# A change to a kernel

A Trainium2 kernel in raw Bass. Each change is traced through the code before it is run; then its result is given, and at the end why.

## The inputs

From the reference program:

~~~python
kernel_name = 'mk_gnn_preln_d2_gnn_r64_96c50f'
~~~

The reference program's inputs, by name, type and shape:

~~~text
x: float32 [50000, 128]
src: int32 [12500]
dst: int32 [12500]
edge_attr_128: float32 [12500, 128]
edge_weight1: float32 [12500, 1]
L0_gnn_W_in: float32 [128, 128]
L0_gnn_b_in: float32 [128]
L0_gnn_Wq: float32 [2, 128, 128]
L0_gnn_bq: float32 [2, 128]
L0_gnn_Wk: float32 [2, 128, 128]
L0_gnn_bk: float32 [2, 128]
L0_gnn_Wv: float32 [2, 128, 128]
L0_gnn_bv: float32 [2, 128]
L0_gnn_We: float32 [2, 1, 128]
L0_gnn_Wskip: float32 [2, 128, 128]
L0_gnn_bskip: float32 [2, 128]
L0_gnn_Wbeta: float32 [2, 384, 1]
L0_gnn_bn_gamma: float32 [2, 128]
L0_gnn_bn_beta: float32 [2, 128]
L1_gnn_u: float32 [64, 128]
L1_gnn_W1a: float32 [256, 256]
L1_gnn_b1a: float32 [256]
L1_gnn_W1b: float32 [256, 128]
L1_gnn_b1b: float32 [128]
L1_gnn_W2a: float32 [384, 256]
L1_gnn_b2a: float32 [256]
L1_gnn_W2b: float32 [256, 128]
L1_gnn_b2b: float32 [128]
~~~

## The kernel

This version passes the check below. Parts that the changes do not touch are left out, as marked.

~~~python
from collections import namedtuple
from contextlib import ExitStack, contextmanager
import concourse.bass as bass
from concourse import mybir
ALU = mybir.AluOpType
ACT = mybir.ActivationFunctionType
F32 = mybir.dt.float32
I32 = mybir.dt.int32
NODES, EDGES, D, HEADS, LAYERS = 50000, 12500, 128, 4, 2
HD = D // HEADS
TILE, TILES = 125, 4
CH = TILE * TILES
NCHUNK, ECHUNK = NODES // CH, EDGES // CH
# ... lines 14 to 16 left out
MAPW = 16
# ... lines 18 to 21 left out
def made(k):
    return k + AHEAD + 1
def pipeline(eng, n, unroll, stages, peel=0):
    head = max(lag for lag, _ in stages) + peel
    turns = (n - head) // unroll
    def peeled(t):
        for lag, stage in stages:
            if 0 <= t - lag < n:
                stage(t - lag, (t - lag) % unroll, (t - lag) // unroll)
    for t in range(head):
        peeled(t)
    with eng.Fori(0, turns) as i:
        for s in range(unroll):
            for lag, stage in stages:
                d = head + s - lag
                stage(unroll * i + d, d % unroll, i + d // unroll)
    for t in range(head + unroll * turns, n + head - peel):
        peeled(t)
@contextmanager
def phase(nc, name):
    sems, begin = [], []
    def sem(n, at=0):
        sems.append(nc.alloc_semaphore(f"{name}_{n}"))
# ... lines 45 to 62 left out
def hold(sp, seen, sem, value):
    sp.wait_ge(sem, value)
    sp.sem_inc(seen, 1)
def rows_of(table, row0):
    return table[bass.ds(row0, CH), :].rearrange("(p j) f -> p (j f)", j=TILES)
def cols_of(table, col0):
    return table[:, bass.ds(col0, CH)]
def move_rows(eng, out, in_, sem, n=16):
    eng.dma_start(out[0:SPLIT], in_[0:SPLIT]).then_inc(sem, n)
    eng.dma_start(out[SPLIT:TILE], in_[SPLIT:TILE]).then_inc(sem, n)
def flat(buf, q):
    return buf[:, q].rearrange("p j f -> p (j f)")
# ... lines 75 to 80 left out
def prepare(nc, a, w, scratch):
    with phase(nc, "prep") as ph, nc.Block() as block:
        loaded, ones_made, pool_made = ph.count("loaded"), ph.count("ones_made"), ph.count("pool_made")
# ... lines 84 to 100 left out
        ps = ph.ps("small")
# ... lines 102 to 229 left out
def to_rows(pe, ps, t, ident, ordered, sem):
    for j in range(TILES):
        last = pe.transpose(ps[0:TILE, j * D:(j + 1) * D], tile_cols(t, j, ordered), ident[:])
    last.then_inc(sem, 1)
def dense_first(nc, a, w, scratch):
    U = 4
    with phase(nc, "first") as ph:
        x = ph.sb("x", [TILE, U, TILES, D])
        xn = ph.sb("xn", [TILE, 2, TILES, D])
# ... lines 239 to 241 left out
        rstd = ph.sb("rstd", [TILE, 2, TILES])
        nb = ph.sb("nb", [TILE, 2, TILES])
        h0 = ph.sb("h0", [128, 2, CH])
        h1 = ph.sb("h1", [128, U, CH])
        sig = ph.sb("sig", [128, 2, CH])
# ... lines 247 to 249 left out
        psX = [ph.ps(f"psX{s}") for s in range(2)]
        psZ = [ph.ps(f"psZ{s}") for s in range(2)]
        x_loaded = ph.loaded("x_loaded", U)
        h1_stored, y_stored = ph.stored("h1_stored", U), ph.stored("y_stored", U)
        names = "stats seen aggr eps rstd nb xn xT h0 w_in h1 xz sig y ystats".split()
        m = Group(**{n: ph.stage(n + "_made") for n in names})
        with nc.Block() as block:
            @block.sync
            def _(sp):
# ... lines 259 to 262 left out
                def store_h(k, q, r):
                    hold(sp, ph.seen, m.h1, made(k))
                    sp.dma_start(cols_of(scratch.hT, k * CH), h1[:, q]).then_inc(h1_stored[q], 16)
                def store_y(k, q, r):
# ... lines 267 to 273 left out
            def _(dve):
                def stats(k, q, r):
# ... lines 276 to 278 left out
                def aggr(k, q, r):
# ... lines 280 to 282 left out
                def bias(k, q, r):
# ... lines 284 to 286 left out
                def make_h1(k, q, r):
# ... lines 288 to 291 left out
                def make_y(k, q, r):
# ... lines 293 to 297 left out
                def ystats(k, q, r):
# ... lines 299 to 302 left out
            def _(pool):
                def make_rstd(k, q, r):
# ... lines 305 to 311 left out
            def _(pe):
                def turn(k, q, r):
# ... lines 314 to 320 left out
                def skip(k, q, r):
# ... lines 322 to 327 left out
            def _(act):
                def make_xn(k, q, r):
# ... lines 330 to 336 left out
                def make_sig(k, q, r):
                    act.wait_ge(m.xz, made(k))
                    act.wait_ge(m.y, made(k - 2))
                    act.activation(sig[:, q % 2], psZ[q % 2][:, 0:CH], ACT.Sigmoid, bias=w.gate_b[:, 0:1]).then_inc(m.sig, 1)
                pipeline(act, NCHUNK, U, [(0, make_xn), (1, make_h0), (4, make_sig)])
def batch_norm_params(nc, w, l):
    with phase(nc, f"bn{l}") as ph, nc.Block() as block:
# ... lines 344 to 350 left out
        def _(dve):
# ... lines 352 to 371 left out
            after(dve.tensor_tensor(tmp[:, 6:7], tmp[:, 1:2], w.bn[:, 0:1], ALU.mult))
            after(dve.tensor_tensor(w.bn[:, 1:2], w.beta[:, l:l + 1], tmp[:, 6:7], ALU.subtract))
# ... lines 374 to 377 left out
def dense_second(nc, a, w, scratch):
    U = 4
    with phase(nc, "second") as ph:
        yin = ph.sb("yin", [128, U, CH])
        hin = ph.sb("hin", [128, U, CH])
        act1 = ph.sb("act1", [128, 2, CH])
        h2 = ph.sb("h2", [128, U, CH])
        rows = ph.sb("rows", [TILE, U, TILES, D])
        sig = ph.sb("sig", [128, 2, CH])
        y = ph.sb("y", [128, U, CH])
        psR = [ph.ps(f"psR{s}") for s in range(2)]
# ... lines 389 to 396 stand in the diff
            def _(sp):
                ph.start(sp)
                def load(k, q, r):
                    hold(sp, ph.seen, m.bn, made(k - U))
# ... lines 401 to 409 stand in the diff
                    sp.dma_start(dst[0:SPLIT], flat(rows, q)[0:SPLIT]).then_inc(rows_stored[q], 16)
                    sp.dma_start(dst[SPLIT:TILE], flat(rows, q)[SPLIT:TILE]).then_inc(rows_stored2[q], 16)
# ... lines 412 to 419 stand in the diff
            def _(act):
                def bn(k, q, r):
                    act.wait_ge(y_loaded[q], 16 * r + 16)
                    act.wait_ge(m.h2, made(k - 2))
                    act.activation(act1[:, q % 2], yin[:, q], ACT.Relu, bias=w.bn[:, 1:2], scale=w.bn[:, 0:1]).then_inc(m.bn, 1)
                def make_rows(k, q, r):
                    act.wait_ge(m.turned, made(k))
                    act.wait_ge(rows_stored[q], 16 * r + 16)
                    act.wait_ge(rows_stored2[q], 16 * r + 16)
                    act.copy(flat(rows, q), psR[q % 2][0:TILE]).then_inc(m.rows, 1)
                def make_sig(k, q, r):
# ... lines 431 to 443 stand in the diff
                    dve.wait_ge(m.sig, made(k))
                    dve.wait_ge(m.ystats, made(k - U))
                    dve.wait_ge(y_stored[q], 16 * r + 16)
                    dve.scalar_tensor_tensor(out=y[:, q], in0=psX[q % 2][:, 0:CH], scalar=w.bskip[:, 1:2],
                                             in1=sig[:, q % 2], op0=ALU.add, op1=ALU.mult).then_inc(m.y, 1)
# ... lines 449 to 474 stand in the diff
        st = ph.sb("st", [TILE, 4, TILES, 6])
        mv = ph.sb("mv", [TILE, 4, TILES, 2])
        ve = ph.sb("ve", [TILE, 4, TILES])
        rstd = ph.sb("rstd", [TILE, 4, TILES])
        nb = ph.sb("nb", [TILE, 4, TILES])
        g = ph.sb("g", [128, 2, CH])
        hid = ph.sb("hid", [128, 2, 2, CH])
        o = ph.sb("o", [TILE, 4, TILES, D])
# ... lines 483 to 492 stand in the diff
            def _(sp):
                ph.start(sp)
                def load(k, q, r):
# ... lines 496 to 506 stand in the diff
                    dst = rows_of(scratch.x1, k * CH)
                    sp.dma_start(dst[0:SPLIT], flat(x1, q)[0:SPLIT]).then_inc(x1_stored[q], 16)
                    sp.dma_start(dst[SPLIT:TILE], flat(x1, q)[SPLIT:TILE]).then_inc(x1_stored2[q], 16)
                def store_o(k, q, r):
                    q4 = q % 4
                    hold(sp, ph.seen, m.o, made(k))
# ... lines 513 to 519 stand in the diff
                for q in range(4):
                    for sems in (o_stored, o_stored2):
                        sp.wait_ge(sems[q], 16 + 16 * len(range(q, NCHUNK, 4)))
            @block.scalar
            def _(act):
# ... lines 525 to 531 stand in the diff
                    act.wait_ge(m.xT, made(k - 2))
                    norm_relu(act, xn[:, q % 2], x1[:, q], rstd[:, q % 4], nb[:, q % 4], m.xn)
                def make_g(k, q, r):
                    act.wait_ge(m.xT, made(k))
                    act.wait_ge(m.hidden, made(k - 2))
                    act.activation(g[:, q % 2], psT[q % 2][:, 0:CH], ACT.Identity).then_inc(m.g, 1)
                def make_hid0(k, q, r):
# ... lines 539 to 547 stand in the diff
                    pool.tensor_tensor(ve[:, q % 4], mv[:, q % 4, :, 1], w.eps[0:TILE, 0:TILES], ALU.add).then_inc(m.eps, 1)
                    pool.wait_ge(m.eps, made(k))
                    pool.tensor_tensor(rstd[:, q % 4], ve[:, q % 4], w.power[0:TILE, 0:TILES], ALU.pow).then_inc(m.rstd, 1)
                def add_bias(k, q, r):
# ... lines 552 to 574 stand in the diff
                    norm_stats(dve, x1[:, q], st[:, q % 4], m.stats)
                def aggr(k, q, r):
                    dve.wait_ge(m.stats, made(k))
                    dve.wait_ge(m.xn, made(k - 4))
                    norm_aggr(dve, st[:, q % 4], mv[:, q % 4], m.seen, m.aggr)
                def bias(k, q, r):
                    dve.wait_ge(m.rstd, made(k))
                    dve.wait_ge(m.xn, made(k - 4))
                    norm_bias(dve, nb[:, q % 4], mv[:, q % 4], rstd[:, q % 4], m.nb)
                def make_hid1(k, q, r):
                    dve.wait_ge(m.hidden, made(k))
                    dve.wait_ge(m.o_ps, made(k - 2))
                    dve.tensor_scalar(hid[:, q % 2, 1], psH[1][:, 0:CH], w.b2u[:, 1:2], 0.0, ALU.add, ALU.max).then_inc(m.hid1, 1)
                def make_o(k, q, r):
                    q4, r4 = q % 4, 2 * r + q // 4
                    dve.wait_ge(m.o_ps, made(k))
                    dve.wait_ge(m.x1b, made(k))
# ... lines 592 to 604 stand in the diff
                    to_T(pe, psT[q % 2], xn[:, q % 2], w.ident, m.xT)
                def hidden(k, q, r):
                    pe.wait_ge(m.g, made(k))
                    pe.wait_ge(m.hid0, made(k - 1))
                    pe.wait_ge(m.hid1, made(k - 1))
                    for h in range(2):
                        last = pe.matmul(psH[h][:, 0:CH], w.W2a[:, 0, h * 128:(h + 1) * 128], g[:, q % 2], start=True, stop=True)
                    last.then_inc(m.hidden, 1)
                def output(k, q, r):
                    pe.wait_ge(m.hid0, made(k))
                    pe.wait_ge(m.hid1, made(k))
                    pe.wait_ge(m.o, made(k - 2))
                    for j in range(TILES):
                        for h in range(2):
# ... lines 619 to 625 stand in the diff
    return scratch.dst_pad[0:1, bass.ds(col0, CH + 2)].to_broadcast([128, CH + 2])
def index_slot(table, e0):
    return table[bass.ds(e0, CH)].rearrange("(p j) -> p j", j=TILES)
def gather(pool, seen, rows, table, index, sem):
    pool.sem_inc(seen, 1)
    for j in range(TILES):
        pool.indirect_dma_start(rows[:, j], None, table, bass.IndirectOffsetOnAxis(index[:, j:j + 1], 0),
                                bounds_check=table.shape[0] - 1, oob_is_err=False).then_inc(sem, 16)
def scatter_ends(pool, seen, table, rows, index, sem):
    pool.sem_inc(seen, 1)
    for j in range(TILES):
        pool.indirect_dma_start(table, bass.IndirectOffsetOnAxis(index[:, j:j + 1], 0), rows[:, j], None,
                                bounds_check=table.shape[0] - 1, oob_is_err=False).then_inc(sem, 16)
def edge_first(nc, a, w, scratch):
    U = 4
    N2 = 2 * TILES
    with phase(nc, "efirst") as ph:
# ... lines 643 to 645 left out
        xn = ph.sb("xn", [TILE, 2, N2, D])
# ... lines 647 to 649 left out
        rstd = ph.sb("rstd", [TILE, U, N2])
        nb = ph.sb("nb", [TILE, U, N2])
# ... lines 652 to 654 left out
        cont = ph.sb("cont", [128, 2, CH])
# ... lines 656 to 659 left out
        sig = ph.sb("sig", [128, CH])
        yw = ph.sb("yw", [128, U, CH])
        ywn = ph.sb("ywn", [128, CH])
        psT = [ph.ps(f"psT{s}") for s in range(2)]
        psW = [ph.ps(f"psW{s}") for s in range(2)]
        psX, psZ = ph.ps("psX"), ph.ps("psZ")
        idx_loaded, win_loaded = ph.loaded("idx_loaded", U), ph.loaded("win_loaded", U)
        moved = ph.loaded("moved", U)
        xd_stored, hd_stored, hs_stored, yw_stored = (ph.stored(n, U) for n in ("xd_stored", "hd_stored", "hs_stored", "yw_stored"))
        names = "stats aggr_seen aggr eps rstd nb xn xT h0 w_in h1d h1s xz sig yw cont begun cnt rcnt ywn ywstats init"
        m = Group(**{n: ph.stage(n + "_made") for n in names.split()})
        per = 16 * 3 * TILES
        with nc.Block() as block:
            @block.sync
            def _(sp):
                ph.start(sp)
                def load(k, q, r):
                    hold(sp, ph.seen, m.stats, made(k - U))
                    sp.dma_start(di[:, q], index_slot(a["dst"], k * CH)).then_inc(idx_loaded[q], 16)
                    sp.dma_start(si[:, q], index_slot(a["src"], k * CH)).then_inc(idx_loaded[q], 16)
# ... lines 680 to 685 stand in the diff
                    hold(sp, ph.seen, moved[q], per * r + per)
                    move_rows(sp, rows_of(scratch.xd, k * CH), x[:, q, 0:TILES].rearrange("p j f -> p (j f)"), xd_stored[q])
                def store_h(k, q, r):
                    hold(sp, ph.seen, m.h1d, made(k))
                    sp.dma_start(cols_of(scratch.hdT, k * CH), h1[:, q, 0]).then_inc(hd_stored[q], 16)
                    hold(sp, ph.seen, m.h1s, made(k))
                    sp.dma_start(cols_of(scratch.hsT, k * CH), h1[:, q, 1]).then_inc(hs_stored[q], 16)
                def store_y(k, q, r):
                    hold(sp, ph.seen, m.yw, made(k))
                    sp.dma_start(cols_of(scratch.ywT, k * CH), yw[:, q]).then_inc(yw_stored[q], 16)
# ... lines 696 to 702 stand in the diff
                    sp.wait_ge(xd_stored[q], 16 + 32 * n)
                    for sems in (hd_stored, hs_stored, yw_stored, rcnt_stored):
                        sp.wait_ge(sems[q], 16 + 16 * n)
            @block.gpsimd
            def _(pool):
                def fetch(k, q, r):
                    pool.wait_ge(idx_loaded[q], 64 * r + 64)
                    pool.wait_ge(m.xn, made(k - U))
                    pool.wait_ge(xd_stored[q], 32 * r + 16)
                    gather(pool, ph.seen, x[:, q, 0:TILES], a["x"], di[:, q], moved[q])
                    gather(pool, ph.seen, x[:, q, TILES:N2], a["x"], si[:, q], moved[q])
                    scatter_ends(pool, ph.seen, scratch.node_map, er[:, q], ei[:, q], moved[q])
                def make_rstd(k, q, r):
                    pool.wait_ge(m.aggr, made(k))
                    pool.wait_ge(m.xn, made(k - U))
# ... lines 718 to 724 stand in the diff
                dve.memset(cnt[:, U - 1, CH - 1:CH], 0.0).then_inc(m.init, 1)
                dve.wait_ge(m.init, made(0))
                def stats(k, q, r):
                    dve.wait_ge(moved[q], per * r + per)
                    dve.wait_ge(m.aggr, made(k - U))
                    norm_stats(dve, x[:, q], st[:, q], m.stats)
                def aggr(k, q, r):
                    dve.wait_ge(m.stats, made(k))
                    dve.wait_ge(m.xn, made(k - U))
                    norm_aggr(dve, st[:, q], mv[:, q], m.aggr_seen, m.aggr)
                def bias(k, q, r):
                    dve.wait_ge(m.rstd, made(k))
                    dve.wait_ge(m.xn, made(k - U))
                    norm_bias(dve, nb[:, q], mv[:, q], rstd[:, q], m.nb)
                def make_h1(k, q, r):
                    dve.wait_ge(m.w_in, made(k))
                    dve.wait_ge(m.xz, made(k - U))
# ... lines 742 to 745 left out
                def make_cont(k, q, r):
                    dve.wait_ge(win_loaded[q], 16 * r + 16)
                    dve.wait_ge(m.ywn, made(k - 2))
                    dve.tensor_tensor(cont[:, q % 2], win[:, q, 2:CH + 2], win[:, q, 1:CH + 1], ALU.is_equal).then_inc(m.cont, 1)
                def count(k, q, r):
# ... lines 751 to 753 left out
                    dve.tensor_tensor_scan(cnt[:, q], begun[:], ones[:], cnt[:, (q - 1) % U, CH - 1:CH], ALU.mult, ALU.add).then_inc(m.cnt, 1)
# ... lines 755 to 757 left out
                def make_yw(k, q, r):
                    dve.wait_ge(m.sig, made(k))
                    dve.wait_ge(yw_stored[q], 16 * r + 16)
                    dve.scalar_tensor_tensor(out=yw[:, q], in0=psX[:, 0:CH], scalar=w.bskip[:, 0:1],
                                             in1=sig[:], op0=ALU.add, op1=ALU.mult).then_inc(m.yw, 1)
                    dve.wait_ge(m.yw, made(k))
                    dve.wait_ge(m.cont, made(k))
                    dve.wait_ge(m.ywstats, made(k - 1))
# ... lines 766 to 772 stand in the diff
                    pe.wait_ge(m.xn, made(k))
                    pe.wait_ge(m.h0, made(k - 1))
                    for j in range(N2):
                        last = pe.transpose(psT[j // TILES][:, (j % TILES) * TILE:(j % TILES + 1) * TILE], xn[:, q % 2, j], w.ident[0:TILE, 0:TILE])
                    last.then_inc(m.xT, 1)
                def first(k, q, r):
                    pe.wait_ge(m.h0, made(k))
# ... lines 780 to 783 left out
                def skip(k, q, r):
                    pe.wait_ge(m.h1d, made(k))
                    pe.wait_ge(m.yw, made(k - 1))
                    pe.matmul(psZ[:, 0:CH], w.gate_h[:, 0], h1[:, q, 0], start=True, stop=True)
                    pe.matmul(psX[:, 0:CH], w.Wskip[:, 0], h1[:, q, 0], start=True, stop=True).then_inc(m.xz, 1)
                pipeline(pe, ECHUNK, U, [(0, turn), (0, first), (0, skip)])
            @block.scalar
            def _(act):
                def make_xn(k, q, r):
                    act.wait_ge(m.nb, made(k))
# ... lines 794 to 800 left out
                def make_sig(k, q, r):
                    act.wait_ge(m.xz, made(k))
                    act.wait_ge(m.yw, made(k - 1))
                    act.activation(sig[:], psZ[:, 0:CH], ACT.Sigmoid, bias=w.gate_b[:, 0:1]).then_inc(m.sig, 1)
                pipeline(act, ECHUNK, U, [(0, make_xn), (0, make_h0), (0, make_sig)])
def map_sources(nc, a, scratch):
    U = 4
    with phase(nc, "map") as ph:
        si = ph.sb("si", [TILE, U, TILES], I32)
        rows = ph.sb("rows", [TILE, U, TILES, MAPW], I32)
        sr = ph.sb("sr", [TILE, U, TILES], I32)
        idx_loaded = ph.loaded("idx_loaded", U)
        moved, stored = ph.loaded("moved", U), ph.stored("stored", U)
        taken = ph.stage("taken")
        per = 16 * TILES
        with nc.Block() as block:
            @block.sync
            def _(sp):
# ... lines 819 to 822 left out
                def store(k, q, r):
# ... lines 824 to 829 left out
            def _(pool):
                def fetch(k, q, r):
# ... lines 832 to 842 left out
def attention(nc, a, w, scratch, l):
    U = 4
    with phase(nc, f"att{l}") as ph:
        hd, hs = ph.sb("hd", [128, U, CH]), ph.sb("hs", [128, U, CH])
# ... lines 847 to 849 left out
        cont, apart = ph.sb("cont", [128, U, CH + 1]), ph.sb("apart", [128, 2, CH])
# ... lines 851 to 855 left out
        yn = ph.sb("yn", [128, U, CH])
        psQ, psK, psA, psX, psZ = (ph.ps(n) for n in ("psQ", "psK", "psA", "psX", "psZ"))
# ... lines 858 to 862 left out
        with nc.Block() as block:
            @block.sync
            def _(sp):
# ... lines 866 to 873 left out
                def store(k, q, r):
# ... lines 875 to 880 left out
            def _(pe):
# ... lines 882 to 895 left out
                def skip(k, q, r):
# ... lines 897 to 949 left out
            def _(dve):
# ... lines 951 to 976 left out
                def sums(k, q, r):
# ... lines 978 to 986 left out
                    dve.tensor_tensor_scan(den[:, s], keep[:, s], ee[:, s, 1], den[:, p, CH - 1:CH], ALU.mult, ALU.add).then_inc(m.den, 1)
# ... lines 988 to 990 left out
                    dve.tensor_tensor_scan(num[:, s], keep[:, s], pv[:, s], num[:, p, CH - 1:CH], ALU.mult, ALU.add).then_inc(m.num, 1)
                def combine(k, q, r):
                    s = q % 2
                    dve.wait_ge(m.xz, made(k))
                    dve.wait_ge(m.o, made(k))
                    dve.scalar_tensor_tensor(out=dx[:, s], in0=psX[:, 0:CH], scalar=w.bskip[:, l:l + 1], in1=o[:, s],
# ... lines 997 to 999 left out
                    dve.scalar_tensor_tensor(out=gx[:, s], in0=th[:, s], scalar=1.0, in1=dx[:, s], op0=ALU.add, op1=ALU.mult).then_inc(m.gx, 1)
                    dve.wait_ge(m.gx, made(k))
                    dve.scalar_tensor_tensor(out=y[:, s], in0=gx[:, s], scalar=0.5, in1=o[:, s], op0=ALU.mult, op1=ALU.add).then_inc(m.y, 1)
                    dve.wait_ge(m.y, made(k))
                    dve.wait_ge(yn_stored[q], 16 * r + 16)
                    dve.wait_ge(m.ystats, made(k - U))
                    dve.scalar_tensor_tensor(out=yn[:, q], in0=cont[:, q, 1:CH + 1], scalar=-1.0, in1=y[:, s], op0=ALU.add, op1=ALU.mult).then_inc(m.yn, 1)
                    dve.wait_ge(m.yn, made(k))
# ... lines 1008 to 1031 stand in the diff
            def _(sp):
                ph.start(sp)
                def load(k, q, r):
                    hold(sp, ph.seen, last_of_slot, made(k - U))
                    hold(sp, ph.seen, m.hn, made(k - U))
                    sp.dma_start(yn[:, q], cols_of(scratch.ydT, col(k))).then_inc(in_loaded[q], 16)
                    sp.dma_start(hd[:, q], cols_of(scratch.hdT, col(k))).then_inc(in_loaded[q], 16)
                    sp.dma_start(win[:, q], edge_window(scratch, col(k))).then_inc(in_loaded[q], 16)
                    if l == 0:
                        sp.dma_start(yw[:, q], cols_of(scratch.ywT, col(k))).then_inc(in_loaded[q], 16)
                    else:
                        sp.dma_start(flat(xd, q), rows_of(scratch.xd, col(k))).then_inc(in_loaded[q], 16)
                def store(k, q, r):
                    hold(sp, ph.seen, m.hn, made(k))
# ... lines 1046 to 1117 stand in the diff
        si = ph.sb("si", [TILE, U, TILES], I32)
        rows = ph.sb("rows", [TILE, U, TILES, D])
        hs = ph.sb("hs", [128, U, CH])
        psT = [ph.ps(f"psT{s}") for s in range(2)]
        idx_loaded = ph.loaded("idx_loaded", U)
        moved, stored = ph.loaded("moved", U), ph.stored("stored", U)
        m = Group(xT=ph.stage("xT_made"), hs=ph.stage("hs_made"))
        per = 16 * TILES
        with nc.Block() as block:
            @block.sync
            def _(sp):
                ph.start(sp)
                def load(k, q, r):
                    hold(sp, ph.seen, m.xT, made(k - U))
                    sp.dma_start(si[:, q], index_slot(scratch.src_row, k * CH)).then_inc(idx_loaded[q], 16)
                def store(k, q, r):
                    hold(sp, ph.seen, m.hs, made(k))
                    sp.dma_start(cols_of(scratch.hsT, k * CH), hs[:, q]).then_inc(stored[q], 16)
# ... lines 1136 to 1139 left out
            def _(pool):
                def fetch(k, q, r):
# ... lines 1142 to 1146 left out
            def _(pe):
                def turn(k, q, r):
# ... lines 1149 to 1153 left out
            def _(act):
                def copy(k, q, r):
                    act.wait_ge(m.xT, made(k))
                    act.wait_ge(stored[q], 16 * r + 16)
                    act.activation(by_edge(hs[:, q]), by_tile(psT[q % 2]), ACT.Identity).then_inc(m.hs, 1)
                pipeline(act, ECHUNK, U, [(0, copy)])
def edge_last(nc, a, w, scratch, out):
    U = 4
    N2 = 2 * TILES
    with phase(nc, "elast") as ph:
# ... lines 1164 to 1167 left out
        xn = ph.sb("xn", [TILE, 2, N2, D])
# ... lines 1169 to 1171 left out
        rstd, nb = ph.sb("rstd", [TILE, 2, N2]), ph.sb("nb", [TILE, 2, N2])
# ... lines 1173 to 1175 left out
        cont = ph.sb("cont", [128, U, CH])
# ... lines 1177 to 1185 left out
        idx_loaded, in_loaded, x_loaded = (ph.loaded(n, U) for n in ("idx_loaded", "in_loaded", "x_loaded"))
# ... lines 1187 to 1191 left out
        with nc.Block() as block:
# ... lines 1193 to 1209 left out
            def _(pool):
                def fetch(k, q, r):
# ... lines 1212 to 1214 left out
                def make_rstd(k, q, r):
# ... lines 1216 to 1221 left out
                def add_bias(k, q, r):
# ... lines 1223 to 1237 left out
            def _(dve):
                dve.memset(tot[:, 1, CH - 1:CH], 0.0).then_inc(m.init, 1)
                dve.wait_ge(m.init, made(0))
                def stats(k, q, r):
# ... lines 1242 to 1245 left out
                def count(k, q, r):
# ... lines 1247 to 1251 left out
                def bias(k, q, r):
# ... lines 1253 to 1271 left out
                def output(k, q, r):
# ... lines 1273 to 1279 left out
            def _(pe):
                def turn(k, q, r):
# ... lines 1282 to 1293 left out
                def output(k, q, r):
# ... lines 1295 to 1308 left out
                def hidden(k, q, r):
# ... lines 1310 to 1326 left out
            def _(act):
                def make_xn(k, q, r):
# ... lines 1329 to 1331 left out
                def make_g(k, q, r):
# ... lines 1333 to 1353 left out
def program(nc, a, out):
    dram = lambda n, s, d=F32: nc.dram_tensor(n, s, d, kind="Internal").ap()
    scratch = Group(
# ... lines 1357 to 1359 left out
        hT=dram("hT", (128, NODES)), yT=dram("yT", (128, NODES)),
        h2=dram("h2_rows", (NODES + EDGES, D)), x1=dram("x1_rows", (NODES + EDGES, D)),
        xd=dram("xd_rows", (EDGES, D)), x1d=dram("x1d_rows", (EDGES, D)),
        hdT=dram("hdT", (128, EDGES)), hsT=dram("hsT", (128, EDGES)), ydT=dram("ydT", (128, EDGES)),
        ywT=dram("ywT", (128, EDGES)), rcntT=dram("rcntT", (128, EDGES)))
    with ExitStack() as ctx:
        sb = lambda n, s, d=F32: ctx.enter_context(nc.sbuf_tensor(n, s, d))
        L = LAYERS
        w = Group(
            W_in=sb("W_in", [128, D]), Wq=sb("Wq", [128, L, D]), Wk=sb("Wk", [128, L, D]), Wv=sb("Wv", [128, L, D]),
            Wskip=sb("Wskip", [128, L, D]), We=sb("We", [1, L, D]), gate_h=sb("gate_h", [128, L, D]),
# ... lines 1371 to 1374 left out
            gate_b=sb("gate_b", [128, L]), gate_bh=sb("gate_bh", [128, L]), b1a=sb("b1a", [128, 2]),
            b1b=sb("b1b", [128, 1]), b2u=sb("b2u", [128, 2]), b2b=sb("b2b", [TILE, D]),
            power=sb("power", [128, 2 * TILES]), eps=sb("eps", [128, 2 * TILES]), two=sb("two", [128, 1]),
            ystats=sb("ystats", [128, 6 * NCHUNK]), ends=sb("ends", [128, 6 * ECHUNK]), wends=sb("wends", [128, 6 * ECHUNK]),
            bn=sb("bn", [128, 2]))
# ... lines 1380 to 1411 left out
~~~

## The check

Each version is built for the chip and then run in the instruction-level simulator with its race detector on. The run must end, and the outputs must be finite and agree with the reference within bounds. A version can fail by a data race, a semaphore race, a deadlock, NaN or inf, wrong values, a read of memory that it has not written, or a refusal by the build. The simulator fills memory that was never written with NaN and refuses most reads of bytes that still belong to an earlier tile.

## Change 1, to the kernel above

~~~diff
--- before.py
+++ after.py
@@ -389,8 +389,7 @@
         psX = [ph.ps(f"psX{s}") for s in range(2)]
         psZ = [ph.ps(f"psZ{s}") for s in range(2)]
         y_loaded, h_loaded = ph.loaded("y_loaded", U), ph.loaded("h_loaded", U)
-        h2_stored, rows_stored, y_stored = (ph.stored(n, U) for n in ("h2_stored", "rows_stored", "y_stored"))
-        rows_stored2 = ph.stored("rows_stored2", U)
+        rows_stored, rows_stored2, y_stored = (ph.stored(n, U) for n in ("rows_stored", "rows_stored2", "y_stored"))
         m = Group(**{n: ph.stage(n + "_made") for n in "bn h2 turned rows xz sig y ystats".split()})
         with nc.Block() as block:
             @block.sync
@@ -401,9 +400,6 @@
                     sp.dma_start(yin[:, q], cols_of(scratch.yT, k * CH)).then_inc(y_loaded[q], 16)
                     hold(sp, ph.seen, m.h2, made(k - U))
                     sp.dma_start(hin[:, q], cols_of(scratch.hT, k * CH)).then_inc(h_loaded[q], 16)
-                def store_h(k, q, r):
-                    hold(sp, ph.seen, m.h2, made(k))
-                    sp.dma_start(cols_of(scratch.hT, k * CH), h2[:, q]).then_inc(h2_stored[q], 16)
                 def store_rows(k, q, r):
                     hold(sp, ph.seen, m.rows, made(k))
                     dst = rows_of(scratch.h2, k * CH)
@@ -412,8 +408,8 @@
                 def store_y(k, q, r):
                     hold(sp, ph.seen, m.y, made(k))
                     sp.dma_start(cols_of(scratch.yT, k * CH), y[:, q]).then_inc(y_stored[q], 16)
-                pipeline(sp, NCHUNK, U, [(0, load), (5, store_h), (6, store_rows), (7, store_y)])
-                for sems in (h2_stored, rows_stored, rows_stored2, y_stored):
+                pipeline(sp, NCHUNK, U, [(0, load), (6, store_rows), (7, store_y)])
+                for sems in (rows_stored, rows_stored2, y_stored):
                     for q in range(U):
                         sp.wait_ge(sems[q], 16 + 16 * (NCHUNK // U))
             @block.scalar
@@ -431,13 +427,12 @@
                     act.wait_ge(m.xz, made(k))
                     act.wait_ge(m.y, made(k - 2))
                     act.activation(sig[:, q % 2], psZ[q % 2][:, 0:CH], ACT.Sigmoid, bias=w.gate_b[:, 1:2]).then_inc(m.sig, 1)
-                pipeline(act, NCHUNK, U, [(0, bn), (2, make_rows), (2, make_sig)])
+                pipeline(act, NCHUNK, U, [(3, make_sig), (0, bn), (3, make_rows)])
             @block.vector
             def _(dve):
                 def make_h2(k, q, r):
                     dve.wait_ge(m.bn, made(k))
                     dve.wait_ge(h_loaded[q], 16 * r + 16)
-                    dve.wait_ge(h2_stored[q], 16 * r + 16)
                     dve.wait_ge(m.xz, made(k - U))
                     dve.tensor_tensor(h2[:, q], act1[:, q % 2], hin[:, q], ALU.add).then_inc(m.h2, 1)
                 def make_y(k, q, r):
@@ -449,26 +444,24 @@
                 def ystats(k, q, r):
                     dve.wait_ge(m.y, made(k))
                     dve.bn_stats(w.ystats[:, bass.ds(k * 6, 6)], y[:, q]).then_inc(m.ystats, 1)
-                pipeline(dve, NCHUNK, U, [(0, make_h2), (3, make_y), (4, ystats)])
+                pipeline(dve, NCHUNK, U, [(1, make_h2), (4, make_y), (5, ystats)])
             @block.tensor
             def _(pe):
                 def turn(k, q, r):
-                    pe.wait_ge(m.h2, made(k))
                     pe.wait_ge(m.rows, made(k - 2))
                     to_rows(pe, psR[q % 2], h2[:, q], w.ident, False, m.turned)
                 def skip(k, q, r):
+                    pe.wait_ge(m.h2, made(k))
                     pe.wait_ge(m.y, made(k - 2))
                     pe.matmul(psZ[q % 2][:, 0:CH], w.gate_h[:, 1], h2[:, q], start=True, stop=True)
                     pe.matmul(psX[q % 2][:, 0:CH], w.Wskip[:, 1], h2[:, q], start=True, stop=True).then_inc(m.xz, 1)
-                pipeline(pe, NCHUNK, U, [(0, turn), (0, skip)])
+                pipeline(pe, NCHUNK, U, [(2, skip), (2, turn)])
 def dense_last(nc, a, w, scratch, out):
     U = 8
     with phase(nc, "last") as ph:
         yin = ph.sb("yin", [128, 4, CH])
-        hin = ph.sb("hin", [128, 4, CH])
-        xin = ph.sb("xin", [TILE, 4, TILES, D])
+        hin, xin, xh = (ph.sb(n, [TILE, 4, TILES, D]) for n in ("hin", "xin", "xh"))
         act1 = ph.sb("act1", [128, 2, CH])
-        h3 = ph.sb("h3", [128, 2, CH])
         x1 = ph.sb("x1", [TILE, 8, TILES, D])
         x1b = ph.sb("x1b", [TILE, 8, TILES, D])
         xn = ph.sb("xn", [TILE, 2, TILES, D])
@@ -483,10 +476,10 @@
         psR, psT = ([ph.ps(f"{n}{s}") for s in range(2)] for n in ("psR", "psT"))
         psH = [ph.ps(f"psH{h}") for h in range(2)]
         psO = [ph.ps(f"psO{s}") for s in range(2)]
-        y_loaded, h_loaded, x_loaded = (ph.loaded(n, 4) for n in ("y_loaded", "h_loaded", "x_loaded"))
+        y_loaded, x_loaded = ph.loaded("y_loaded", 4), ph.loaded("x_loaded", 4)
         x1_stored, x1_stored2 = ph.stored("x1_stored", 8), ph.stored("x1_stored2", 8)
         o_stored, o_stored2 = ph.stored("o_stored", 4), ph.stored("o_stored2", 4)
-        names = "bn h3 turned x1 x1b stats seen aggr eps rstd nb xn xT g hidden hid0 hid1 o_ps o"
+        names = "bn xh turned x1 x1b stats seen aggr eps rstd nb xn xT g hidden hid0 hid1 o_ps o"
         m = Group(**{n: ph.stage(n + "_made") for n in names.split()})
         with nc.Block() as block:
             @block.sync
@@ -496,11 +489,8 @@
                     q4, r4 = q % 4, 2 * r + q // 4
                     hold(sp, ph.seen, m.bn, made(k - 4))
                     sp.dma_start(yin[:, q4], cols_of(scratch.yT, k * CH)).then_inc(y_loaded[q4], 16)
-                    hold(sp, ph.seen, m.h3, made(k - 4))
-                    sp.dma_start(hin[:, q4], cols_of(scratch.hT, k * CH)).then_inc(h_loaded[q4], 16)
-                def load_x(k, q, r):
-                    q4 = q % 4
-                    hold(sp, ph.seen, m.x1, made(k - 4))
+                    hold(sp, ph.seen, m.xh, made(k - 4))
+                    move_rows(sp, flat(hin, q4), rows_of(scratch.h2, k * CH), x_loaded[q4])
                     move_rows(sp, flat(xin, q4), rows_of(a["x"], k * CH), x_loaded[q4])
                 def store_x1(k, q, r):
                     hold(sp, ph.seen, m.x1, made(k))
@@ -513,7 +503,7 @@
                     dst = rows_of(out, k * CH)
                     sp.dma_start(dst[0:SPLIT], flat(o, q4)[0:SPLIT]).then_inc(o_stored[q4], 16)
                     sp.dma_start(dst[SPLIT:TILE], flat(o, q4)[SPLIT:TILE]).then_inc(o_stored2[q4], 16)
-                pipeline(sp, NCHUNK, U, [(0, load), (2, load_x), (8, store_x1), (16, store_o)])
+                pipeline(sp, NCHUNK, U, [(0, load), (7, store_x1), (15, store_o)])
                 for q in range(8):
                     for sems in (x1_stored, x1_stored2):
                         sp.wait_ge(sems[q], 16 + 16 * len(range(q, NCHUNK, 8)))
@@ -525,7 +515,7 @@
                 def bn(k, q, r):
                     q4, r4 = q % 4, 2 * r + q // 4
                     act.wait_ge(y_loaded[q4], 16 * r4 + 16)
-                    act.wait_ge(m.h3, made(k - 2))
+                    act.wait_ge(m.turned, made(k - 2))
                     act.activation(act1[:, q % 2], yin[:, q4], ACT.Relu, bias=w.bn[:, 1:2], scale=w.bn[:, 0:1]).then_inc(m.bn, 1)
                 def make_xn(k, q, r):
                     act.wait_ge(m.nb, made(k))
@@ -539,9 +529,14 @@
                     act.wait_ge(m.hidden, made(k))
                     act.wait_ge(m.o_ps, made(k - 2))
                     act.activation(hid[:, q % 2, 0], psH[0][:, 0:CH], ACT.Relu, bias=w.b2u[:, 0:1]).then_inc(m.hid0, 1)
-                pipeline(act, NCHUNK, U, [(10, make_hid0), (6, make_xn), (0, bn), (8, make_g)])
+                pipeline(act, NCHUNK, U, [(9, make_hid0), (5, make_xn), (0, bn), (7, make_g)])
             @block.gpsimd
             def _(pool):
+                def add_h2(k, q, r):
+                    q4, r4 = q % 4, 2 * r + q // 4
+                    pool.wait_ge(x_loaded[q4], 64 * r4 + 64)
+                    pool.wait_ge(m.x1, made(k - 4))
+                    pool.tensor_tensor(xh[:, q4], xin[:, q4], hin[:, q4], ALU.add).then_inc(m.xh, 1)
                 def make_rstd(k, q, r):
                     pool.wait_ge(m.aggr, made(k))
                     pool.wait_ge(m.xn, made(k - 4))
@@ -552,23 +547,17 @@
                     pool.wait_ge(m.x1, made(k))
                     pool.wait_ge(m.o, made(k - 8))
                     pool.tensor_tensor(x1b[:, q], x1[:, q], w.b2b[:].rearrange("p (o f) -> p o f", o=1).to_broadcast([TILE, TILES, D]), ALU.add).then_inc(m.x1b, 1)
-                pipeline(pool, NCHUNK, U, [(0, make_rstd), (2, add_bias)])
+                pipeline(pool, NCHUNK, U, [(0, add_h2), (3, make_rstd), (5, add_bias)])
             @block.vector
             def _(dve):
-                def make_h3(k, q, r):
-                    q4, r4 = q % 4, 2 * r + q // 4
-                    dve.wait_ge(m.bn, made(k))
-                    dve.wait_ge(h_loaded[q4], 16 * r4 + 16)
-                    dve.wait_ge(m.turned, made(k - 2))
-                    dve.tensor_tensor(h3[:, q % 2], act1[:, q % 2], hin[:, q4], ALU.add).then_inc(m.h3, 1)
                 def make_x1(k, q, r):
-                    q4, r4 = q % 4, 2 * r + q // 4
+                    q4 = q % 4
                     dve.wait_ge(m.turned, made(k))
-                    dve.wait_ge(x_loaded[q4], 32 * r4 + 32)
+                    dve.wait_ge(m.xh, made(k))
                     dve.wait_ge(x1_stored[q], 16 * r + 16)
                     dve.wait_ge(x1_stored2[q], 16 * r + 16)
                     dve.wait_ge(m.x1b, made(k - 8))
-                    dve.tensor_tensor(flat(x1, q), psR[q % 2][0:TILE], flat(xin, q4), ALU.add).then_inc(m.x1, 1)
+                    dve.tensor_tensor(flat(x1, q), psR[q % 2][0:TILE], flat(xh, q4), ALU.add).then_inc(m.x1, 1)
                 def stats(k, q, r):
                     dve.wait_ge(m.x1, made(k))
                     dve.wait_ge(m.aggr, made(k - 4))
@@ -592,13 +581,13 @@
                     dve.wait_ge(o_stored[q4], 16 * r4 + 16)
                     dve.wait_ge(o_stored2[q4], 16 * r4 + 16)
                     dve.tensor_tensor(flat(o, q4), psO[q % 2][0:TILE], flat(x1b, q), ALU.add).then_inc(m.o, 1)
-                pipeline(dve, NCHUNK, U, [(10, make_hid1), (5, bias), (3, make_x1), (12, make_o), (3, stats), (1, make_h3), (3, aggr)])
+                pipeline(dve, NCHUNK, U, [(9, make_hid1), (4, bias), (2, make_x1), (11, make_o), (2, stats), (2, aggr)])
             @block.tensor
             def _(pe):
                 def turn(k, q, r):
-                    pe.wait_ge(m.h3, made(k))
+                    pe.wait_ge(m.bn, made(k))
                     pe.wait_ge(m.x1, made(k - 2))
-                    to_rows(pe, psR[q % 2], h3[:, q % 2], w.ident, False, m.turned)
+                    to_rows(pe, psR[q % 2], act1[:, q % 2], w.ident, False, m.turned)
                 def turn_back(k, q, r):
                     pe.wait_ge(m.xn, made(k))
                     pe.wait_ge(m.g, made(k - 2))
@@ -619,7 +608,7 @@
                             last = pe.matmul(psO[q % 2][0:TILE, j * D:(j + 1) * D], tile_cols(hid[:, q % 2, h], j, False), w.W2b[:, h],
                                              start=(h == 0), stop=(h == 1))
                     last.then_inc(m.o_ps, 1)
-                pipeline(pe, NCHUNK, U, [(2, turn), (9, hidden), (7, turn_back), (11, output)])
+                pipeline(pe, NCHUNK, U, [(1, turn), (8, hidden), (6, turn_back), (10, output)])
 def by_edge(t):
     return t.rearrange("f (p j) -> f j p", j=TILES)
 def edge_window(scratch, col0):
@@ -680,6 +669,7 @@
                     sp.dma_start(ei[:, q], index_slot(scratch.end_index, k * CH)).then_inc(idx_loaded[q], 16)
                     sp.dma_start(er[:, q].rearrange("p j w -> p (j w)"), scratch.edge_row[bass.ds(k * CH, CH), :].rearrange(
                         "(p j) w -> p (j w)", j=TILES)).then_inc(idx_loaded[q], 16)
+                def load_window(k, q, r):
                     hold(sp, ph.seen, m.begun, made(k - U))
                     sp.dma_start(win[:, q], edge_window(scratch, k * CH)).then_inc(win_loaded[q], 16)
                 def store_x(k, q, r):
@@ -696,7 +686,7 @@
                 def store_rcnt(k, q, r):
                     hold(sp, ph.seen, m.rcnt, made(k))
                     sp.dma_start(cols_of(scratch.rcntT, k * CH), rcnt[:, q]).then_inc(rcnt_stored[q], 16)
-                pipeline(sp, ECHUNK, U, [(0, load), (2, store_x), (3, store_h), (3, store_rcnt), (3, store_y)])
+                pipeline(sp, ECHUNK, U, [(0, load), (2, load_window), (2, store_x), (5, store_h), (5, store_rcnt), (5, store_y)])
                 for q in range(U):
                     n = len(range(q, ECHUNK, U))
                     sp.wait_ge(moved[q], per * n)
@@ -718,7 +708,7 @@
                     pool.tensor_tensor(ve[:, q], mv[:, q, :, 1], w.eps[0:TILE, 0:N2], ALU.add).then_inc(m.eps, 1)
                     pool.wait_ge(m.eps, made(k))
                     pool.tensor_tensor(rstd[:, q], ve[:, q], w.power[0:TILE, 0:N2], ALU.pow).then_inc(m.rstd, 1)
-                pipeline(pool, ECHUNK, U, [(0, fetch), (1, make_rstd)])
+                pipeline(pool, ECHUNK, U, [(2, make_rstd), (0, fetch)])
             @block.vector
             def _(dve):
                 dve.memset(ones[:], 1.0)
@@ -766,7 +756,7 @@
                     dve.scalar_tensor_tensor(out=ywn[:], in0=cont[:, q % 2], scalar=-1.0, in1=yw[:, q], op0=ALU.add, op1=ALU.mult).then_inc(m.ywn, 1)
                     dve.wait_ge(m.ywn, made(k))
                     dve.bn_stats(w.wends[:, bass.ds(k * 6, 6)], ywn[:]).then_inc(m.ywstats, 1)
-                pipeline(dve, ECHUNK, U, [(1, bias), (0, stats), (0, aggr), (1, make_h1), (1, make_cont), (1, count), (1, make_yw)])
+                pipeline(dve, ECHUNK, U, [(0, stats), (0, aggr), (2, bias), (3, make_h1), (3, make_cont), (3, count), (3, make_yw)])
             @block.tensor
             def _(pe):
                 def turn(k, q, r):
@@ -1008,24 +998,24 @@
                     dve.bn_stats(w.ends[:, bass.ds(k * 6, 6)], yn[:, q]).then_inc(m.ystats, 1)
                 pipeline(dve, ECHUNK, U, [(0, product), (3, combine), (0, maximum), (1, sums)])
 def edge_update(nc, a, w, scratch, l):
-    U = 2
+    U = 6
     with phase(nc, f"upd{l}") as ph:
         yn, hd, yw = (ph.sb(n, [128, U, CH]) for n in ("yn", "hd", "yw"))
         xd = ph.sb("xd", [TILE, U, TILES, D])
         win = ph.sb("win", [128, U, CH + 2], I32)
         cont = ph.sb("cont", [128, U, CH])
-        yb, act1, hn = (ph.sb(n, [128, U, CH]) for n in ("yb", "act1", "hn"))
-        actw, hw, sig, yw2, ywn = (ph.sb(n, [128, U, CH]) for n in ("actw", "hw", "sig", "yw2", "ywn"))
+        yb, act1, actw, sig, yw2, ywn = (ph.sb(n, [128, 2, CH]) for n in ("yb", "act1", "actw", "sig", "yw2", "ywn"))
+        hn, hw = ph.sb("hn", [128, U, CH]), ph.sb("hw", [128, U, CH])
         rows = ph.sb("rows", [TILE, U, TILES, D])
-        psR = [ph.ps(f"psR{s}") for s in range(U)]
-        psX = [ph.ps(f"psX{s}") for s in range(U)]
-        psZ = [ph.ps(f"psZ{s}") for s in range(U)]
+        psR = [ph.ps(f"psR{s}") for s in range(2)]
+        psX = [ph.ps(f"psX{s}") for s in range(2)]
+        psZ = [ph.ps(f"psZ{s}") for s in range(2)]
         in_loaded = ph.loaded("in_loaded", U)
         hn_stored, rows_stored = ph.stored("hn_stored", U), ph.stored("rows_stored", U)
         names = "cont yb bn hn turned rows bnw hw xz sig yw2 ywn ywstats init"
         m = Group(**{n: ph.stage(n + "_made") for n in names.split()})
         table = scratch.h2 if l == 0 else scratch.x1
-        last_of_slot = m.ywstats if l == 0 else m.rows
+        last_of_slot = m.hw if l == 0 else m.rows
         col = lambda k: (ECHUNK - 1) * CH - k * CH
         with nc.Block() as block:
             @block.sync
@@ -1046,72 +1036,73 @@
                     sp.dma_start(cols_of(scratch.hdT, col(k)), hn[:, q]).then_inc(hn_stored[q], 16)
                     hold(sp, ph.seen, m.rows, made(k))
                     move_rows(sp, rows_of(table, NODES + (ECHUNK - 1) * CH - k * CH), flat(rows, q), rows_stored[q])
-                pipeline(sp, ECHUNK, U, [(0, load), (1, store)])
+                pipeline(sp, ECHUNK, U, [(0, load), (5, store)])
                 for q in range(U):
                     sp.wait_ge(hn_stored[q], 16 + 16 * len(range(q, ECHUNK, U)))
                     sp.wait_ge(rows_stored[q], 16 + 32 * len(range(q, ECHUNK, U)))
             @block.vector
             def _(dve):
-                dve.memset(yb[:, U - 1, 0:1], 0.0).then_inc(m.init, 1)
+                dve.memset(yb[:, 1, 0:1], 0.0).then_inc(m.init, 1)
                 dve.wait_ge(m.init, made(0))
                 def spread(k, q, r):
                     dve.wait_ge(in_loaded[q], 64 * r + 64)
                     dve.tensor_tensor(cont[:, q], win[:, q, 2:CH + 2], win[:, q, 1:CH + 1], ALU.is_equal).then_inc(m.cont, 1)
                     dve.wait_ge(m.cont, made(k))
                     dve.wait_ge(m.yb, made(k - 1))
-                    dve.wait_ge(m.bn, made(k - U))
-                    dve.tensor_tensor_scan(yb[:, q, ::-1], cont[:, q, ::-1], yn[:, q, ::-1], yb[:, 1 - q, 0:1],
+                    dve.wait_ge(m.bn, made(k - 2))
+                    dve.tensor_tensor_scan(yb[:, q % 2, ::-1], cont[:, q, ::-1], yn[:, q, ::-1], yb[:, 1 - q % 2, 0:1],
                                            ALU.mult, ALU.subtract).then_inc(m.yb, 1)
                 def make_h(k, q, r):
                     dve.wait_ge(m.bn, made(k))
                     dve.wait_ge(hn_stored[q], 16 * r + 16)
                     dve.wait_ge(m.turned, made(k - U))
-                    dve.tensor_tensor(hn[:, q], act1[:, q], hd[:, q], ALU.add).then_inc(m.hn, 1)
+                    dve.tensor_tensor(hn[:, q], act1[:, q % 2], hd[:, q], ALU.add).then_inc(m.hn, 1)
                     if l == 0:
                         dve.wait_ge(m.bnw, made(k))
                         dve.wait_ge(m.xz, made(k - U))
-                        dve.tensor_tensor(hw[:, q], actw[:, q], hd[:, q], ALU.add).then_inc(m.hw, 1)
-                    else:
-                        dve.wait_ge(m.turned, made(k))
-                        dve.wait_ge(rows_stored[q], 32 * r + 16)
-                        dve.tensor_tensor(flat(rows, q), psR[q][0:TILE], flat(xd, q), ALU.add).then_inc(m.rows, 1)
+                        dve.tensor_tensor(hw[:, q], actw[:, q % 2], hd[:, q], ALU.add).then_inc(m.hw, 1)
+                def make_rows(k, q, r):
+                    dve.wait_ge(m.turned, made(k))
+                    dve.wait_ge(rows_stored[q], 32 * r + 16)
+                    dve.tensor_tensor(flat(rows, q), psR[q % 2][0:TILE], flat(xd, q), ALU.add).then_inc(m.rows, 1)
                 def make_y(k, q, r):
                     dve.wait_ge(m.sig, made(k))
-                    dve.scalar_tensor_tensor(out=yw2[:, q], in0=psX[q][:, 0:CH], scalar=w.bskip[:, 1:2],
-                                             in1=sig[:, q], op0=ALU.add, op1=ALU.mult).then_inc(m.yw2, 1)
+                    dve.scalar_tensor_tensor(out=yw2[:, q % 2], in0=psX[q % 2][:, 0:CH], scalar=w.bskip[:, 1:2],
+                                             in1=sig[:, q % 2], op0=ALU.add, op1=ALU.mult).then_inc(m.yw2, 1)
                     dve.wait_ge(m.yw2, made(k))
-                    dve.scalar_tensor_tensor(out=ywn[:, q], in0=cont[:, q], scalar=-1.0, in1=yw2[:, q], op0=ALU.add, op1=ALU.mult).then_inc(m.ywn, 1)
+                    dve.scalar_tensor_tensor(out=ywn[:, q % 2], in0=cont[:, q], scalar=-1.0, in1=yw2[:, q % 2], op0=ALU.add, op1=ALU.mult).then_inc(m.ywn, 1)
                     dve.wait_ge(m.ywn, made(k))
-                    dve.bn_stats(w.wends[:, bass.ds(k * 6, 6)], ywn[:, q]).then_inc(m.ywstats, 1)
-                pipeline(dve, ECHUNK, U, [(0, spread), (0, make_h)] + [(0, make_y)] * (l == 0))
+                    dve.bn_stats(w.wends[:, bass.ds(k * 6, 6)], ywn[:, q % 2]).then_inc(m.ywstats, 1)
+                pipeline(dve, ECHUNK, U, [(0, spread), (2, make_h), (5, make_y) if l == 0 else (4, make_rows)])
             @block.scalar
             def _(act):
                 def bn(k, q, r):
                     act.wait_ge(m.yb, made(k))
-                    act.wait_ge(m.hn, made(k - U))
-                    act.activation(act1[:, q], yb[:, q], ACT.Relu, bias=w.bn[:, 1:2], scale=w.bn[:, 0:1]).then_inc(m.bn, 1)
+                    act.wait_ge(m.hn, made(k - 2))
+                    act.activation(act1[:, q % 2], yb[:, q % 2], ACT.Relu, bias=w.bn[:, 1:2], scale=w.bn[:, 0:1]).then_inc(m.bn, 1)
                     if l == 0:
-                        act.wait_ge(m.hw, made(k - U))
-                        act.activation(actw[:, q], yw[:, q], ACT.Relu, bias=w.bn[:, 1:2], scale=w.bn[:, 0:1]).then_inc(m.bnw, 1)
-                        act.wait_ge(m.xz, made(k))
-                        act.wait_ge(m.yw2, made(k - U))
-                        act.activation(sig[:, q], psZ[q][:, 0:CH], ACT.Sigmoid, bias=w.gate_b[:, 1:2]).then_inc(m.sig, 1)
-                        act.wait_ge(m.turned, made(k))
-                        act.wait_ge(rows_stored[q], 32 * r + 16)
-                        act.copy(flat(rows, q), psR[q][0:TILE]).then_inc(m.rows, 1)
-                pipeline(act, ECHUNK, U, [(0, bn)])
+                        act.wait_ge(m.hw, made(k - 2))
+                        act.activation(actw[:, q % 2], yw[:, q], ACT.Relu, bias=w.bn[:, 1:2], scale=w.bn[:, 0:1]).then_inc(m.bnw, 1)
+                def make_sig(k, q, r):
+                    act.wait_ge(m.xz, made(k))
+                    act.wait_ge(m.yw2, made(k - 2))
+                    act.activation(sig[:, q % 2], psZ[q % 2][:, 0:CH], ACT.Sigmoid, bias=w.gate_b[:, 1:2]).then_inc(m.sig, 1)
+                    act.wait_ge(m.turned, made(k))
+                    act.wait_ge(rows_stored[q], 32 * r + 16)
+                    act.copy(flat(rows, q), psR[q % 2][0:TILE]).then_inc(m.rows, 1)
+                pipeline(act, ECHUNK, U, [(4, make_sig), (1, bn)] if l == 0 else [(1, bn)])
             @block.tensor
             def _(pe):
                 def turn(k, q, r):
                     pe.wait_ge(m.hn, made(k))
-                    pe.wait_ge(m.rows, made(k - U))
-                    to_rows(pe, psR[q], hn[:, q], w.ident, True, m.turned)
+                    pe.wait_ge(m.rows, made(k - 2))
+                    to_rows(pe, psR[q % 2], hn[:, q], w.ident, True, m.turned)
                     if l == 0:
                         pe.wait_ge(m.hw, made(k))
-                        pe.wait_ge(m.yw2, made(k - U))
-                        pe.matmul(psZ[q][:, 0:CH], w.gate_h[:, 1], hw[:, q], start=True, stop=True)
-                        pe.matmul(psX[q][:, 0:CH], w.Wskip[:, 1], hw[:, q], start=True, stop=True).then_inc(m.xz, 1)
-                pipeline(pe, ECHUNK, U, [(0, turn)])
+                        pe.wait_ge(m.yw2, made(k - 2))
+                        pe.matmul(psZ[q % 2][:, 0:CH], w.gate_h[:, 1], hw[:, q], start=True, stop=True)
+                        pe.matmul(psX[q % 2][:, 0:CH], w.Wskip[:, 1], hw[:, q], start=True, stop=True).then_inc(m.xz, 1)
+                pipeline(pe, ECHUNK, U, [(3, turn)])
 def edge_sources(nc, a, w, scratch):
     U = 4
     with phase(nc, "esrc") as ph:
~~~

### Trace

1. Hunks in order.
- dense_second: `store_h` and `h2_stored` go; lags move; the `m.h2` wait moves from `turn` to `skip`, which now runs first.
- dense_last: `h3`, `make_h3`, `h_loaded`, `load_x` go; `hin` becomes rows of `scratch.h2`; new `xh`, `m.xh`, pool stage `add_h2`; PE transposes `act1`; lags drop by one.
- edge_first: `load_window` splits off; SP, pool and DVE lags move.
- edge_update: U goes 2 to 6; six buffers and the PSUM tiles keep 2 slots; `last_of_slot` becomes `m.hw` for l == 0; `make_rows` and `make_sig` split off; lags move.

2. `pipeline`: at step t, stage (lag) handles k = t − lag, in list order. edge_update with n = 25, U = 6: SP head 5, turns 3, tail t = 23..29; DVE head 5 or 4; all k = 0..24 are covered.

3. dense_second, `h2[:, q]` overwrite. `make_h2(k)` loses `h2_stored`; its reader is gone too. It still waits `m.xz` made(k−4), but `turn(k−4)` now follows `skip(k−4)` and also reads `h2`. Is that read ordered? `make_h2(k)` waits `m.bn` made(k). ACT runs bn(k) at t = k, after make_rows(k−4) at t = k−1, which waits `m.turned` made(k−4). For k = 4: make_rows(0) at t = 3 precedes bn(4). The chain closes it. `turn(k)` reading `h2` follows `skip(k)`'s `pe.wait_ge(m.h2, made(k))` in the PE stream.

4. dense_second cycles. ACT t: make_sig(t−3) needs xz(t−3), y(t−5); bn(t) needs h2(t−2); make_rows(t−3) needs turned(t−3). DVE t: h2(t−1) needs bn(t−1); y(t−4) needs sig(t−4), made at ACT t−1. PE t: skip(t−2) needs h2(t−2) from DVE t−1. SP t: load(t), store_rows(t−6), store_y(t−7). make_rows(k) needs store_rows(k−4) at SP t = k+2, behind load(k+2), which holds on bn(k−2): earlier. make_y(k) needs store_y(k−4) at SP k+3, behind load(k+3) (bn(k−1), h2(k−1)) and store_rows(k−3): all earlier. No edge points forward in time.

5. The removed store to `scratch.hT`: dense_last no longer reads it. The printed edge phases read `hdT`, `hsT`, `h2`. The order of phases in `program` is left out.

6. dense_last, value. Before: x1 = T(act1 + h2ᵀ) + x. Now: T(act1) + (x + h2 rows). `scratch.h2` rows 0..NODES are written by `store_rows` via `rows_of(scratch.h2, k * CH)` and read with the same view; both transposes pass `ordered=False`. edge_update writes only rows from `NODES` up. The sums agree up to rounding.

7. `x_loaded[q4]`: two `move_rows`, each two DMAs of 16, give 64 per load. Slot 0: k = 0 waits 64, k = 4 (r4 = 1) 128, k = 96 (r = 12, r4 = 24) 1600. Can a later load fill the count? load(k+4) holds on `m.xh` made(k), after `add_h2(k)` passed its wait, so one generation is in flight. That hold also guards `hin` and `xin`. `xh[:, q4]` overwrite waits `m.x1` made(k−4), its only reader. `act1` overwrite waits `m.turned` made(k−2). The pool add has three SBUF operands on 125 partitions; its pool neighbours touch `ve`, `rstd`, `x1b`, not `xh`.

8. dense_last cycles. `make_x1(k)` (DVE t = k+2) needs xh(k) at pool t = k, behind make_rstd(k−4) and add_bias(k−6), which needs o(k−14) (DVE k−3): earlier. It needs store_x1(k−8) at SP k−1, behind load(k−1) (bn(k−5), xh(k−5)) and store_o(k−17). make_o(k) (DVE k+11) needs store_o(k−4) at SP k+11, behind load(k+11), holding on xh(k+7), which needs x1(k+3) at DVE k+5, and store_x1(k+4) from DVE k+6. bias(k) at DVE k+4 needs rstd(k) at pool k+3, behind add_h2(k+3), needing x1(k−1). ACT t: hid0(t−9), xn(t−5), bn(t) needing turned(t−2) at PE t−1. PE t: turn(t−1) needs bn(t−1), x1(t−3). No cycle appears. Space: `xh` adds 8192 bytes, `h3` frees 4000.

9. edge_first cycles. Pool t: make_rstd(t−2), fetch(t). DVE t: stats(t) needs fetch(t), which needs xn(t−4) and store_x(t−4) at SP t−2. bias(t−2) needs rstd(t−2), issued ahead of fetch(t). make_h1(t−3) needs xn(t−3), behind sig(t−4) on ACT, which needs h1d(t−4), yw(t−5): DVE t−1 and t−2. make_yw(k) needs store_y(k−4) at SP k+1, behind load(k+1) (stats(k−3)), load_window(k−1) (begun(k−5)), store_x(k−1). All earlier. `make_cont(k)` needs load_window(k) at SP k+2, behind load(k+2) holding on stats(k−2), met.

10. edge_first index buffers. load(k) holds on stats(k−4), which waited for `moved` at 192·(r+1), so `di`, `si`, `ei`, `er` are free. `win` keeps its `m.begun` hold. Part of `count` is left out.

11. edge_update loads, l == 0. load(k) holds on hw(k−6) and hn(k−6). `hd` readers: hn, hw, direct. `yw`: bnw, waited by hw. `yn`, `win`: yb and cont precede bn, which hn waits on. For l == 1, `xd` is guarded by `m.rows`. `in_loaded` at 64r+64 has one generation in flight.

12. `cont[:, q]` overwrite. For l == 0, `make_y(k−6)` reads `cont[:, q]` in the ywn instruction; previously `last_of_slot = m.ywstats` ordered it through the load. Now? make_y(k−6) runs at DVE t = k−1, spread(k) at t = k. After ywn comes `dve.wait_ge(m.ywn, made(k))` in the same stream, so ywn(k−6) completes before spread(k) issues. For k = 6: make_y(0) at t = 5, spread(6) at t = 6. U = 6 with lag 5 is just enough.

13. Two-slot buffers. `yb`: waits bn(k−2) and yb(k−1); the carry at k = 0 is `yb[:, 1, 0:1]`, the memset cell; U even keeps parity. `act1`, `actw`, `sig`, `psR`, `psX` each wait at k−2. `psZ` overwrite waits yw2(k−2), which waited on sig(k−2). `yw2` is read by ywn(k−2), closed by the ywn wait. `ywn` slot is read by bn_stats(k−2) with no ywstats wait: is it ordered? make_y(k) writes ywn after `dve.wait_ge(m.sig, made(k))`; no chain to ywstats(k−2) runs there. A chain by way of DVE: yw2(k−1) is issued later on the same engine and waited on at `dve.wait_ge(m.yw2, ...)`; the Trainium skill, PSUM page, states the VectorE queue is strict FIFO. Waiting on a later DVE instruction's completion covers the earlier read of bn_stats(k−2).

14. edge_update cycles. DVE t: spread(t) needs bn(t−2) (ACT t−1, needing yb(t−2), hn(t−4)); make_h(t−2) needs bn(t−2), store(t−8) at SP t−3. ACT t: make_sig(t−4) needs xz(t−4), from hw(t−4) at DVE t−2, and yw2(t−6) at DVE t−1. spread(t) needs load(t), behind store(t−6), needing rows(t−6) at ACT t−2 or DVE t−2. Acyclic. Space: 6 × (7×2000 + 2008 − 2000 + 2000 + 2×2048) ≈ 109 KB plus 24 KB, well inside 208 KiB; six PSUM banks.

15. Forecast. No cycle and no wrong count turned up. The riskiest access is the `ywn[:, q % 2]` overwrite, which lost its `m.ywstats` chain and rests on `dve.wait_ge(m.yw2, made(k))`; a detector that does not credit this would report a race. Next is `cont`, closed by the `m.ywn` wait. A pass is expected.

Verdict before the run: it passes the check (chance of passing: 66 in 100).

### Result

The version passed the check.

## Why change 1 passed

A near version read memory that it had not written, or went out of bounds:

~~~text
RuntimeError: Attempt to read data for sbuf tensor second_h2 (id: 140) accessed memory that's potentially conflicting with
  - upd0_hd (line 53, 
~~~

From that version to this one:

~~~diff
--- before.py
+++ after.py
@@ -449,8 +449,8 @@
             def _(pe):
                 def turn(k, q, r):
-                    pe.wait_ge(m.h2, made(k))
                     pe.wait_ge(m.rows, made(k - 2))
                     to_rows(pe, psR[q % 2], h2[:, q], w.ident, False, m.turned)
                 def skip(k, q, r):
+                    pe.wait_ge(m.h2, made(k))
                     pe.wait_ge(m.y, made(k - 2))
                     pe.matmul(psZ[q % 2][:, 0:CH], w.gate_h[:, 1], h2[:, q], start=True, stop=True)
~~~

The weakest place is the PE stream of dense_second. The change reorders it to `[(2, skip), (2, turn)]`, so `skip(k)` becomes the first reader of `h2[:, q]`. The rule comes from the code: where another engine writes the buffer, a wait that covers the producer, directly or by a chain, must stand ahead of the first read in the engine's stream. The change moves `pe.wait_ge(m.h2, made(k))` into `skip`. `turn(k)` follows it in the same stream and is covered by the same wait. The Trainium skill, "Trainium Architecture — The Big Picture", states that engines run in parallel and synchronize only through semaphores, so for chunks 0 and 1 nothing else ties `skip` on PE to `make_h2` on VectorE.

The near version left that wait in `turn`. With this stage order, `skip(0)` would wait only on `m.y` at made(−2), which names no chunk of this phase, and its matmuls would read `h2[:, 0]` before `make_h2(0)` wrote it. The message fits: a read of `second_h2` while the bytes still belonged to `upd0_hd`, a tile of another phase. The message does not name the instruction, so the `psZ` matmul of `skip` is likely. In the original kernel the same wait in `turn` was enough, because `[(0, turn), (0, skip)]` ran `turn` first. `skip(1)` is exposed in the same way, since `turn(0)` waits only for chunk 0. From k = 2 on, `skip(k)` waits on `m.y` at made(k−2), and `make_y(k−2)` at DVE step k+2 stands behind `make_h2(k)` at step k+1 in the VectorE stream.

On a chip. No chip run of this version is shown, and a pass in the simulator leaves that open.

The trace in hindsight. Step 3 decided it: `turn(k)` reads `h2` behind the `m.h2` wait now in `skip(k)`. Step 14's printed formula is false; its "≈ 109 KB" is right. Per slot, yn, hd, yw, cont, hn and hw take 6×2000 bytes, `win` 2008, `xd` and `rows` 2×2048, which is 18104. Six slots give 108624, the value the words state, but the printed formula evaluates to 6×20104 = 120624. The conclusion stands. Step 1's "lags drop by one" is false for the pool stream of dense_last, where `make_rstd` goes from 0 to 3 and `add_bias` from 2 to 5, and for `load` and `bn`, which stay at 0. Step 5 says the printed edge phases read `hsT` and `h2`, but the printed edge lines only write them. The pass settles the `ywn` doubt of steps 13 and 15 and the `cont` question of step 12, for the simulator's detector only. Step 5 rested on the left-out phase order, step 10 on left-out lines of `count`, and steps 4, 8, 9 and 14 on unseen semaphore start values.

To carry over. When a change reorders the stages of one engine's pipeline in raw Bass, find which stage is now the first reader of each buffer that another engine writes and check that a wait that covers the producer, directly or by a chain, stands in that stage or ahead of it in the stream, not only in the one that used to run first.
